# A change to a kernel

A Trainium2 kernel in raw Bass. Each change is traced through the code before it is run; then its result is given, and at the end why.

## The inputs

From the reference program:

~~~python
kernel_name = 'mk_hybrid_d1_jaxref_r4_208a9e'
~~~

The reference program's inputs, by name, type and shape:

~~~text
L0_attn_a_x: float32 [4, 2048, 256]
L0_attn_a_w_qkv: float32 [256, 768]
L0_attn_a_w_proj: float32 [256, 256]
L0_attn_a_b_proj: float32 [256]
L0_attn_b_Wq: float32 [256, 256]
L0_attn_b_Wk: float32 [256, 256]
L0_attn_b_Wv: float32 [256, 256]
L0_attn_b_Wo: float32 [256, 256]
L0_ffn_CB: float32 [256, 256]
L0_ffn_SCB: float32 [256]
L0_ffn_bias: float32 [256]
~~~

## The kernel

This version passes the check below. Parts that the changes do not touch are left out, as marked.

~~~python
from contextlib import ExitStack, contextmanager
import numpy as np
import concourse.bass as bass
from concourse import mybir
F32 = mybir.dt.float32
BF16 = mybir.dt.bfloat16
F32R = mybir.dt.float32r
ALU = mybir.AluOpType
ACT = mybir.ActivationFunctionType
AX = mybir.AxisListType.X
P = 128
B, S, C = 4, 2048, 256
H, D = 16, 16
HG = 4
NG = H // HG
STEPS = B * NG
KC = C // P
QG = 4
GW = S // QG
TG = GW // P
NT = S // P
WIN = 32
WQ = 64
NW = S // WQ
PAD = WIN
SP_ = S + 2 * PAD
X_RING = 8
A_RING = 4
M_RING = 3
RING = 4
PARTS = 3
ROWS = 6 * D
TOPS = 3 * HG
TOP_ROWS = slice(6 * D, 6 * D + 3 * HG)
VW = D + 1
# ... lines 36 to 38 left out
LOWS = 4
BUFS = 3
# ... lines 41 to 47 left out
def constants():
# ... lines 49 to 57 left out
    first, last = mid & (kk >= WIN), mid & (kk < P + WIN)
    win_q = np.stack([np.concatenate([first, mid], 1), np.concatenate([mid, mid], 1),
                      np.concatenate([mid, last], 1)], 1)
# ... lines 61 to 63 left out
    first, last = mid & (k >= WIN), mid & (k < P - WIN)
    n = GW // WQ
    win_k = np.stack([np.concatenate([first] + [mid] * (n - 1), 1), np.concatenate([mid] * n, 1),
                      np.concatenate([mid] * (n - 1) + [last], 1)], 1)
    win_k = np.where(win_k, 0.0, NEG).astype(f)
    own_top = np.zeros((PARTS, HG, HG, S // 2), np.uint32)
    for j in range(HG):
        own_top[:, j, j] = 0x3F803F80
    idx = np.arange(S, dtype=f)
    scale = (f(1.0) / (np.power(f(10000.0), np.arange(0, D, 2, dtype=f) / f(D)) + np.finfo(f).eps)).astype(f)
    ang = (idx[:, None] * scale[None, :]).astype(f)
    pos = np.stack([np.sin(ang), np.cos(ang)], -1).reshape(S, D).astype(f)
# ... lines 76 to 79 left out
    return {"ident": ident, "causal_kq": causal_kq, "causal_q": causal_q,
            "win_q": np.ascontiguousarray(win_q.reshape(P, -1)), "win_k": np.ascontiguousarray(win_k.reshape(P, -1)),
            "pos_t": pos_t, "own_top": own_top.reshape(TOPS, HG, -1).view(f), "spread": np.ascontiguousarray(spread)}
class Memory:
# ... lines 84 to 89 left out
    def sem(self, name):
        s = self.ctx.enter_context(self.nc.semaphore(f"{self.tag}_{name}", num=self.first_sem + len(self.sems)))
        self.sems.append(s)
        return s
# ... lines 94 to 98 left out
def setup_phase(nc, dram, con, w):
    with ExitStack() as ctx:
        m = Memory(nc, ctx, w["first_sem"], "setup")
        loaded = [m.sem(f"loaded{i}") for i in range(3)]
        cb_scaled, cb_turned, upper_done, done = (m.sem(n) for n in ("cb_scaled", "cb_turned", "upper_done", "done"))
# ... lines 104 to 107 left out
        zeroed, bias_upper, bias_lower, bias_picked = (
            m.sem(n) for n in ("zeroed", "bias_upper", "bias_lower", "bias_picked"))
# ... lines 110 to 114 left out
        loads = [[(full["qkv_a"][:], rows(dram["w_qkv"])), (w["ident"][:], con["ident"])],
# ... lines 116 to 121 left out
        with nc.Block() as block:
# ... lines 123 to 151 left out
            def _(act):
                for name, x, i in splits:
# ... lines 154 to 157 left out
                    act.activation(w[name][:, UPPER], x[:], ACT.Copy).then_inc(upper_done, 1)
                act.wait_ge(loaded[2], 16 * len(loads[2]))
                act.activation(halves[:, UPPER], full_bias[:], ACT.Copy).then_inc(bias_upper, 1)
# ... lines 161 to 167 left out
            def _(pe):
                pe.wait_ge(loaded[0], 16 * len(loads[0]))
                pe.wait_ge(cb_scaled, KC)
                for k in range(KC):
                    for n in range(KC):
                        last = pe.transpose(turned[:, k, n * P:(n + 1) * P], cb[:, n, k * P:(k + 1) * P], w["ident"][:])
                last.then_inc(cb_turned, 1)
        m.barrier_and_clear()
def token_phase(nc, dram, con, w, scr, tag, src, dst, attn, w_proj, b_proj, has_ffn, w_qkv, pos, windows):
# ... lines 177 to 181 left out
    NGR = B * QG
# ... lines 183 to 185 left out
    with ExitStack() as ctx:
# ... lines 187 to 202 left out
        x_in = [m.sem(f"x_in{i}") for i in range(X_RING)]
        x_out = [m.sem(f"x_out{i}") for i in range(X_RING)]
        power_set, ones_set, zeros_set, stats_done = (m.sem(n) for n in ("power_set", "ones_set", "zeros_set", "stats_done"))
        mv_done, var_done, minus_done, rstd_done, shift_done, xn_done, turned, upper_done, halves_done = (
            {k: m.sem(f"{n}_{k}") for k in kinds}
            for n in ("mv_done", "var_done", "minus_done", "rstd_done", "shift_done", "xn_done", "turned", "upper_done", "halves_done"))
        y_done, y_added = m.sem("y_done"), m.sem("y_added")
        if w_proj is not None:
            at = m.sb("at", [P, A_RING, KC, GW])
            inv = m.sb("inv", [P, A_RING, KC, GW])
            inv_in = [m.sem(f"inv_in{i}") for i in range(A_RING)]
            at_in = [m.sem(f"at_in{i}") for i in range(A_RING)]
            last_sums = m.sb("last_sums", [P, 2, HG * S // P])
            sums_in, inverted, inv_out, scaled = (m.sem(n) for n in ("sums_in", "inverted", "inv_out", "scaled"))
        if w_qkv is not None:
# ... lines 218 to 220 left out
            QKB = 2 if w_proj is not None else 4
            qk_bank = [m.ps(f"qk_bank{k}", [P, GW]) for k in range(QKB)]
            v_bank = [m.ps(f"v_bank{k}", [P, 2, C]) for k in range(2)]
            qk_done, hi_done, rest_done, mid_done, low_done = (
                m.sem(n) for n in ("qk_done", "hi_done", "rest_done", "mid_done", "low_done"))
            parts_out = [m.sem(f"parts_out{i}") for i in range(RING)]
            v_done, v_copied = m.sem("v_done"), m.sem("v_copied")
            v_out = [m.sem(f"v_out{i}") for i in range(RING)]
            if pos:
                pos_sb = m.sb("pos", [P, S], F32R)
                spread = m.sb("spread", [P, P], F32R)
                pos_zero, pos_in, pos_set = m.sem("pos_zero"), m.sem("pos_in"), m.sem("pos_set")
                pos_full, spread_full = R[:].rearrange("p r n -> p (r n)"), m.sb("spread_full", [P, P])
            if windows:
                zeros = m.sb("zeros", [PAD, B * H * VW])
                pads_out = m.sem("pads_out")
        LAST_HEADS = slice((STEPS - 1) * HG, STEPS * HG)
        def last_heads(x):
            return x[LAST_HEADS, :].rearrange("h (x c) -> (h x) c", c=HG * S // P)
# ... lines 240 to 248 left out
        with nc.Block() as block:
            @block.sync
            def _(sp):
                def tokens(x, g):
                    return x(g // QG)[:, g % QG * TG:(g % QG + 1) * TG, :]
                v_of = scr["v"].rearrange("s (b c) -> s b c", b=B) if scr else None
                def load_inv(g):
                    for k in range(KC):
                        src = attn["inv"].rearrange("(b k h) s -> b k h s", b=B, k=KC)[
                            g // QG, k, :, g % QG * GW:(g % QG + 1) * GW]
                        sp.dma_start(inv[:, g % A_RING, k, :], src.unsqueeze(1).broadcast_to([H // KC, D, GW])
                                     ).then_inc(inv_in[g % A_RING], 16)
                def load_at(g):
                    cols = slice(g % QG * GW, (g % QG + 1) * GW)
                    sp.dma_start(at[:, g % A_RING], attn["out"].rearrange("(b k h) d s -> b (h d) k s", b=B, k=KC)[
                        g // QG, :, :, cols]).then_inc(at_in[g % A_RING], 16)
                def load_x(g):
                    sp.dma_start(X[:, g % X_RING], tokens(src, g)).then_inc(x_in[g % X_RING], 16)
                for g in range(X_RING):
# ... lines 268 to 273 left out
                    if g == 0 and pos:
                        sp.wait_ge(pos_zero, 2)
                        sp.dma_start(pos_full[0:2 * D], con["pos_t"]).then_inc(pos_in, 16)
                        sp.dma_start(spread_full[0:2 * D], con["spread"]).then_inc(pos_in, 16)
# ... lines 278 to 280 left out
                if windows:
                    sp.wait_ge(zeros_set, 1)
                    for first in (0, PAD + S):
                        sp.dma_start(scr["v"][first:first + PAD], zeros[:]).then_inc(pads_out, 16)
                n_qk = n_v = 0
                for t in range(NGR + max(lag.values()) + 2):
                    g = t - 1
                    if w_proj is not None and 0 <= g < NGR - A_RING:
                        sp.wait_ge(scaled, g + 1)
                        if g + A_RING == (B - 1) * QG:
# ... lines 291 to 310 left out
                    if 0 <= g < NGR:
                        for i in range(4):
                            sp.wait_ge(low_done, n_qk + 1)
                            sp.wait_ge(mid_done, n_qk + 1)
                            sp.wait_ge(hi_done, n_qk + 1)
                            sp.dma_start(
                                scr["qk"][i // 2][g // QG * 2 + i % 2, :, :, :,
                                                  g % QG * GW:(g % QG + 1) * GW].rearrange("h d p s -> (h d) p s"),
# ... lines 319 to 323 left out
                            first = PAD + (g % QG) * GW + i // 2 * 2 * P
                            sp.dma_start(v_of[first:first + 2 * P, g // QG].rearrange("(u p) c -> p u c", p=P),
# ... lines 326 to 335 left out
                if windows:
                    sp.wait_ge(pads_out, 32)
            @block.vector
            def _(dve):
                n_stat = n_qk = 0
                dve.memset(power[:], -0.5).then_inc(power_set, 1)
                if windows:
# ... lines 343 to 348 left out
                for stage, g in slots(["project", "stat_f", "turn_f", "ffn", "turn_q", "qkv_0", "qkv_1", "stat_q"] if w_proj is not None else
# ... lines 350 to 380 left out
                    if stage in ("qkv_0", "qkv_1"):
                        for i in range(2):
# ... lines 383 to 385 left out
                            if n_qk >= RING:
                                dve.wait_ge(mid_done, n_qk - RING + 1)
                                dve.wait_ge(low_done, n_qk - RING + 1)
# ... lines 389 to 392 left out
            def _(pool):
# ... lines 394 to 398 left out
                for stage, g in slots(["rstd_q", "scale_a", "rstd_f", "qkv_0", "qkv_1"]):
# ... lines 400 to 421 left out
                    if stage in ("qkv_0", "qkv_1"):
                        for i in range(2):
# ... lines 424 to 427 left out
                            pool.tensor_tensor(parts[:, n_qk % RING, 2, :], R[:, n_qk % RING, :], parts[:, n_qk % RING, 1, :],
                                               ALU.subtract).then_inc(low_done, 1)
                            n_qk += 1
            @block.scalar
            def _(act):
                n_qk = n_v = 0
                if pos:
                    act.wait_ge(pos_in, 32)
                    act.activation(pos_sb[:], pos_full, ACT.Copy).then_inc(pos_set, 1)
                    act.activation(spread[:], spread_full[:], ACT.Copy).then_inc(pos_set, 1)
                for stage, g in slots(["turn_f", "norm_q", "turn_q", "qkv_0", "qkv_1", "norm_f"] if w_proj is not None else
# ... lines 439 to 449 left out
                    if stage in ("turn_f", "turn_q"):
                        k = stage[-1]
                        for c in range(KC):
# ... lines 453 to 459 left out
                            act.activation(xT[k][:, g % 2, UPPER, c, :], t_bank[c][:], ACT.Copy).then_inc(upper_done[k], 1)
                    if stage in ("qkv_0", "qkv_1"):
                        def hi(n):
# ... lines 463 to 465 left out
                            act.activation(parts[:, n % RING, 0, :], qk_bank[n % QKB][:], ACT.Copy).then_inc(hi_done, 1)
                        def mid(n):
                            act.wait_ge(rest_done, n + 1)
                            act.activation(parts[:, n % RING, 1, :], R[:, n % RING, :], ACT.Copy).then_inc(mid_done, 1)
                        def values():
# ... lines 471 to 476 left out
                            act.activation(v_rows[:, n_v % RING, :, :, 0:D],
                                           v_bank[n_v % 2][:].rearrange("p u (h d) -> p u h d", h=H),
                                           ACT.Copy).then_inc(v_copied, 1)
# ... lines 480 to 490 left out
            def _(pe):
# ... lines 492 to 494 left out
                for stage, g in slots(["project", "turn_f", "ffn", "turn_q", "qkv_0", "qkv_1"] if w_proj is not None else
                                      ["qkv_0", "turn_q", "qkv_1"]):
                    if stage in ("project", "ffn"):
# ... lines 498 to 502 left out
                        for i in range(2):
# ... lines 504 to 506 left out
                            for x in range(2):
                                bank = y_bank[n % 2][:, x, :]
                                rows = slice((2 * i + x) * P, (2 * i + x + 1) * P)
                                if bias:
                                    last = pe.matmul(bank, w["ones"][:], w[bias][:], start=True, stop=False)
                                if stage == "project":
                                    for c in range(KC):
                                        last = pe.matmul(bank, at[:, g % A_RING, c, rows], w[w_proj][:, c, :],
                                                         start=(c == 0 and not bias), stop=(c == KC - 1))
                                else:
                                    for p, (c, x_half, w_half) in enumerate(PRODUCTS):
                                        last = pe.matmul(bank, xT["f"][:, g % 2, x_half, c, rows], w["ffn"][:, w_half, c, :],
                                                         start=(p == 0 and not bias), stop=(p == len(PRODUCTS) - 1))
                            last.then_inc(y_done, 1)
                    if stage in ("turn_f", "turn_q"):
# ... lines 522 to 524 left out
                        if n:
                            before, gb = t_uses[n - 1]
                            pe.wait_ge(halves_done[before[-1]], KC * (gb + 1))
                        for c in range(KC):
                            for i in range(TG):
                                last = pe.transpose(t_bank[c][:, i * P:(i + 1) * P],
                                                    xn[k][:, g % 2, i, c * P:(c + 1) * P], w["ident"][:])
                            last.then_inc(turned[k], 1)
                    if stage in ("qkv_0", "qkv_1"):
                        pe.wait_ge(halves_done["q"], KC * (g + 1))
                        for i in (0, 1) if stage == "qkv_0" else (2, 3):
                            if n_qk >= QKB:
                                pe.wait_ge(rest_done, n_qk - QKB + 1)
                            if pos:
                                pe.matmul(qk_bank[n_qk % QKB][:], spread[:], pos_sb[:, g % QG * GW:(g % QG + 1) * GW],
                                          start=True, stop=False)
                            for p, (c, x_half, w_half) in enumerate(PRODUCTS):
                                last = pe.matmul(qk_bank[n_qk % QKB][:], w[w_qkv][:, w_half, c, i * P:(i + 1) * P],
                                                 xT["q"][:, g % 2, x_half, c, :], start=(p == 0 and not pos),
                                                 stop=(p == len(PRODUCTS) - 1))
                            last.then_inc(qk_done, 1)
                            n_qk += 1
                            if i % 2:
                                if n_v >= 2:
                                    pe.wait_ge(v_copied, n_v - 1)
                                for x in range(2):
                                    rows = slice((i // 2 * 2 + x) * P, (i // 2 * 2 + x + 1) * P)
                                    for p, (c, x_half, w_half) in enumerate(PRODUCTS):
                                        last = pe.matmul(v_bank[n_v % 2][:, x, :], xT["q"][:, g % 2, x_half, c, rows],
                                                         w[w_qkv][:, w_half, c, 2 * C:3 * C], start=(p == 0),
                                                         stop=(p == len(PRODUCTS) - 1))
                                last.then_inc(v_done, 1)
                                n_v += 1
        m.barrier_and_clear()
def attention_phase(nc, con, w, scr, tag, windows, score_scale):
    KW = P + 2 * WIN
    QT = NT
    if windows:
        units = [(g, None, None, 0) for g in range(QG)]
    else:
        units = []
        for g in range(QG):
            full, diag = list(range(TG * g)), list(range(TG * g, TG * (g + 1)))
            if full:
                diag.append(diag.pop(0))
            for i in range(max(len(full), TG)):
                units += [(g, kb, kb, max(0, kb - TG * g) * P) for x in (full, diag) for kb in x[i:i + 1]]
    U = len(units)
    last_unit = {g: max(u for u in range(U) if units[u][0] == g) for g in range(QG)}
    if windows:
        jobs = [(g, j, t, 0, 2 * KW, 1) for g in range(QG) for t in range(g * TG, (g + 1) * TG, 2) for j in range(HG)]
    else:
        jobs = []
        for t in range(QT):
            g, own = t // TG, (t % TG + 1) * P
            heads = min(HG, 1 << (GW // own).bit_length() - 1)
            jobs += [(g, j, t, c, GW, 1) for c in range(g) for j in range(HG)]
            jobs += [(g, j, t, g, own, heads) for j in range(0, HG, heads)]
    weight = [sum(GW - x[3] for x in units[:u + 1]) for u in range(U)]
    cols = [sum(x[4] * x[5] for x in jobs[:i + 1]) for i in range(len(jobs))]
    unit_of = [min(u for u in range(U) if cols[i] * weight[-1] <= weight[u] * cols[-1] + 1) for i in range(len(jobs))]
    jobs_at = [[i for i in range(len(jobs)) if unit_of[i] == u] for u in range(U)]
    group_jobs = [sum(1 for x in jobs if x[0] <= g) for g in range(QG)]
    LEAD = U - 1 if windows else U // 2
    INVERT_AT = (2, 0) if windows else (1, U // 2)
    turn_at = [unit_of[group_jobs[g] - 1] + (1 if windows else 2) for g in range(QG)]
    with ExitStack() as ctx:
        m = Memory(nc, ctx, w["first_sem"], tag)
        QA = m.sb("QA", [P, BUFS, HG, SP_], BF16)
        KA = m.sb("KA", [P, BUFS, HG, SP_], BF16)
        VT = NW if windows else NT
        V_LOADS = VT // NT
        V_BUFS = 1 if windows else 2
        OUTS = HG + 1
        V = m.sb("V", [P, V_BUFS, VT, H, VW])
        probs = m.sb("probs", [P, 2, HG, GW])
        o_sb = m.sb("o_sb", [P, 2, 2 * GW])
        part = m.sb("part", [P, HG, QT, QG])
        top = m.sb("top", [P, 2, HG, TG])
        neg = m.sb("neg", [P, TG, HG])
        rest = m.sb("rest", [P, TG, HG])
        top_parts = m.sb("top_parts", [P, 2, TG, PARTS, HG], BF16)
        low = m.sb("low", [P, LOWS, GW], BF16)
        if windows:
            mask_f = probs[:, 0, 0:3, :].rearrange("p a n -> p (a n)")
            mask_k = m.sb("mask_k", [P, 3, GW], BF16)
            mask_q = m.sb("mask_q", [P, 3, 2 * KW])
        else:
            mask_f = probs[:, 0, 0, 0:P]
            mask_k = m.sb("mask_k", [P, P], BF16)
            mask_q = m.sb("mask_q", [P, GW])
        junk = m.sb("junk", [P, 2, GW], BF16)
        step_sums = m.sb("step_sums", [P, 2, HG * S // P])
        s_bank = m.ps("s_bank", [P, 2, 2, GW])
        m_bank = [m.ps(f"m_bank{i}", [P, GW]) for i in range(M_RING)]
# ... lines 620 to 626 stand in the diff
        low_in = m.sem("low_in")
        out_done = [m.sem(f"out_done{i}") for i in range(2)]
        s_done, exp_done, pv_done = m.sem("s_done"), m.sem("exp_done"), m.sem("pv_done")
        m_done, m_free, top_done = m.sem("m_done"), m.sem("m_free"), m.sem("top_done")
        neg_done, split_1, split_2, split_3, split_4, top_turned, low_done = (
            m.sem(n) for n in ("neg_done", "split_1", "split_2", "split_3", "split_4", "top_turned", "low_done"))
        o_copied = m.sem("o_copied")
        EARLY = S // 2 + P
        def load(queue, step, buf, arrived, operands=(0, 1), first=0, end=S):
            for which in operands:
                blocks, dst = ((Q_BLOCKS, QA), (K_BLOCKS, KA))[which]
                for i, part in enumerate(blocks):
                    src = scr["qk"][which].rearrange("o h d p s -> (o h) d p s")[step * HG:(step + 1) * HG, :, part, first:end]
                    queue.dma_start(dst[BLOCK_ROWS[i], buf, :, PAD + first:PAD + end],
                                    src.rearrange("j d s -> d j s")).then_inc(arrived, 16)
        def load_v(sp, batch, g):
            src = scr["v"].rearrange("s (b c) -> s b c", b=B)[:, batch]
            if batch:
                sp.wait_ge(v_in[g], 16 * V_LOADS * batch)
            tiles = VT // QG
            for i, first in enumerate((0, WQ) if windows else (PAD,)):
                dst = V[:, batch % V_BUFS, g * tiles + i:(g + 1) * tiles:V_LOADS]
                first += g * GW
                sp.dma_start(dst.rearrange("p u h c -> p u (h c)"),
                             src[first:first + GW].rearrange("(u p) c -> p u c", p=P)).then_inc(v_in[g], 16)
        def next_values(n):
            v = n - LEAD - 1
            if windows:
                return [(v // U // NG + 1, v % U, v + 1)] if 0 <= v < (STEPS - NG) * U and v // U % NG == NG - 1 else []
            return [(v // U // NG + 1, g, v // U * U) for g in range(QG)
                    ] if 0 <= v < (STEPS - NG) * U and v % (NG * U) == 0 else []
        def slots():
            return [(n, (n - LEAD) // U, (n - LEAD) % U) for n in range(STEPS * U + LEAD + 2)]
        def exp_at(k):
            return 0 <= k < STEPS
        def turned_in(n):
            return [(k, g) for k in range(STEPS) for g in range(QG) if k * U + turn_at[g] == n]
        def copied_in(n):
            return [(k, g) for k in range(STEPS) for g in range(QG) if k * U + LEAD + last_unit[g] + 1 == n]
        def arrivals(k):
            return k // BUFS + 1
        order = []
        for n, k, u in slots():
            todo = [(n // U, "job", i) for i in jobs_at[n % U]] if n < STEPS * U else []
# ... lines 671 to 677 stand in the diff
            for j in range(HG):
                if exp_at(k):
                    order.append((k, "scores", (u, j)))
# ... lines 681 to 688 stand in the diff
        for n, x in enumerate(ring):
            reads_before[n] = reads_before.get(n - 1, {"job": 0, "turn_top": 0}) | {
                x[1]: reads_before.get(n - 1, {"job": 0, "turn_top": 0})[x[1]] + 1}
        def bank_of(*use):
            return m_bank[place[use] % M_RING]
        def wait_bank(pe, *use):
            n = place[use] - M_RING
            if n >= 0:
                what = ring[n][1]
                pe.wait_ge({"job": m_free, "turn_top": low_done}[what], reads_before[n][what])
        with nc.Block() as block:
            @block.sync
            def _(sp):
                def step_heads(x, k):
                    return x[k * HG:(k + 1) * HG, :].rearrange("h (x c) -> (h x) c", c=HG * S // P)
                def store_inverse(k):
                    sp.wait_ge(inverted, k + 1)
                    sp.dma_start(step_heads(scr["inv"], k), step_sums[:, 1]).then_inc(inv_out, 16)
                load(sp, 0, 0, qk_first, (0,), end=EARLY)
# ... lines 708 to 720 stand in the diff
                            sp.wait_ge(pv_done, done)
                        load_v(sp, batch, g)
                    if u == 0 and 0 < k < STEPS:
                        sp.wait_ge(s_done, 2 * k * U)
                    if u < 2 and 0 <= k < STEPS - 2:
                        load(sp, k + 2, (k + 2) % BUFS, qk_in[(k + 2) % BUFS], operands=(u,))
# ... lines 727 to 732 stand in the diff
                        if g % 2:
                            sp.wait_ge(o_copied, k * QG + g + 1)
                            cols = slice((g - 1) * GW, (g + 1) * GW)
                            half = g // 2
                            for j in range(HG):
                                sp.dma_start(scr["out"][k * HG + j, :, cols],
                                    o_sb[32 * j:32 * j + D, half, :]).then_inc(out_done[half], 16)
                            sp.dma_start(scr["sums"][k * HG:(k + 1) * HG, cols],
# ... lines 741 to 747 stand in the diff
                n_half = n_pv = 0
                def scores(k, u, j):
                    nonlocal n_half
                    g, kb, _, off = units[u]
                    buf = k % BUFS
                    if j == 0 and u == last_unit.get(g - 1, -1) + 1:
# ... lines 754 to 760 stand in the diff
                    if windows:
                        v = 0 if g == 0 else 2 if g == QG - 1 else 1
                        pe.matmul(bank, w["ident_b"][:], mask_k[:, v, :], start=True, stop=False)
                        for n in range(GW // WQ):
                            q0 = g * GW + n * WQ
                            last = pe.matmul(bank[:, n * WQ:(n + 1) * WQ], KA[0:ROWS + TOPS, buf, j, q0:q0 + P],
                                             QA[0:ROWS + TOPS, buf, j, PAD + q0:PAD + q0 + WQ],
                                             start=False, stop=(n == GW // WQ - 1))
                    else:
                        diag = kb >= TG * g
                        last = pe.matmul(bank[:, off:GW], KA[0:ROWS + TOPS, buf, j, PAD + kb * P:PAD + (kb + 1) * P],
                                         QA[0:ROWS + TOPS, buf, j, PAD + g * GW + off:PAD + (g + 1) * GW],
                                         start=True, stop=not diag)
                        if diag:
                            last = pe.matmul(bank[:, off:off + P], w["ident_b"][:], mask_k[:],
                                             start=False, stop=True)
                    if j % 2:
                        last.then_inc(s_done, 1)
                        n_half += 1
                def values(k, u):
                    nonlocal n_pv
                    g, kb, _, off = units[u]
                    buf = k // NG % V_BUFS
                    first = u == last_unit.get(g - 1, -1) + 1
                    pe.wait_ge(exp_done, 2 * n_pv + 2)
                    if first and k % NG == 0:
                        pe.wait_ge(v_in[g], 16 * V_LOADS * (k // NG + 1))
                    if first and not k * QG + g:
                        pe.wait_ge(o_set, 1)
                    if first and k * QG + g:
                        pe.wait_ge(o_copied, k * QG + g)
                    if windows:
                        for n in range(GW // WQ):
                            for j in range(HG):
                                last = pe.matmul(o_bank[32 * j:32 * j + VW, n * WQ:(n + 1) * WQ],
                                                 V[:, buf, g * (GW // WQ) + n, k % NG * HG + j, :],
                                                 probs[:, n_pv % 2, j, n * WQ:(n + 1) * WQ], start=True, stop=True)
                    else:
                        for j in range(HG):
                            last = pe.matmul(o_bank[32 * j:32 * j + VW, off:GW], V[:, buf, kb, k % NG * HG + j, :],
                                             probs[:, n_pv % 2, j, off:GW], start=first, stop=(u == last_unit[g]))
                    last.then_inc(pv_done, 1)
                    n_pv += 1
                def maxima(k, i):
                    g, j, t, c, n, heads = jobs[i]
                    buf = k % BUFS
                    if i == 0 and not k:
                        pe.wait_ge(pads_set, 4)
                    if i == 0 and not k:
                        pe.wait_ge(qk_first, 16 * ROW_LOADS)
                    if i == (group_jobs[1] if not k else 0):
                        pe.wait_ge(qk_in[buf], 16 * ROW_LOADS * arrivals(k))
                    wait_bank(pe, k, "job", i)
                    bank = bank_of(k, "job", i)
                    q_tile = lambda t, j=j: QA[0:ROWS, buf, j, PAD + t * P:PAD + (t + 1) * P]
                    if windows:
                        for x in range(2):
                            last = pe.matmul(bank[:, x * KW:(x + 1) * KW], q_tile(t + x),
                                             KA[0:ROWS, buf, j, (t + x) * P:(t + x) * P + KW], start=True, stop=True)
                    else:
                        for h in range(heads):
                            last = pe.matmul(bank[:, h * n:(h + 1) * n], q_tile(t, j + h),
                                             KA[0:ROWS, buf, j + h, PAD + c * GW:PAD + c * GW + n], start=True, stop=True)
                    last.then_inc(m_done, 1)
                for k, what, x in order:
                    if what == "scores":
                        scores(k, *x)
                    elif what == "values":
                        values(k, x)
                    elif what == "job":
                        maxima(k, x)
                    else:
                        wait_bank(pe, k, what, x)
                        n = k * QG + x
                        pe.wait_ge(split_4, n + 1)
                        for t in range(TG):
                            last = pe.matmul(bank_of(k, what, x)[TOP_ROWS, t * P:(t + 1) * P],
                                             top_parts[:, n % 2, t].rearrange("p r j -> p (r j)"), w["ident_b"][:],
                                             start=True, stop=True)
                        last.then_inc(top_turned, 1)
            @block.scalar
            def _(act):
                load(act, 0, 0, qk_first, (1,), end=EARLY)
                load(act, 0, 0, qk_in[0], (1,), first=EARLY)
                act.dma_start(mask_f, con["win_k" if windows else "causal_kq"]).then_inc(mask_k_in, 16)
                act.wait_ge(mask_k_in, 16)
# ... lines 847 to 852 stand in the diff
                        off = units[u][3]
                        for half in range(2):
                            act.wait_ge(s_done, n_half + 1)
                            if n_pv >= 2 and half == 0:
                                act.wait_ge(pv_done, n_pv - 1)
                            act.activation(probs[:, n_pv % 2, 2 * half:2 * half + 2, off:GW],
                                           s_bank[:, n_half % 2, :, off:GW], ACT.Exp,
# ... lines 860 to 879 stand in the diff
                dve.memset(part[:], LOWEST).then_inc(part_set, 1)
                dve.memset(o_bank[:], 0.0).then_inc(o_set, 1)
                dve.wait_ge(part_set, 1)
                dve.wait_ge(mask_q_in, 16)
                def invert(k):
                    dve.wait_ge(sums_in, 16 * (k + 1))
                    if k:
                        dve.wait_ge(inv_out, 16 * k)
                    dve.reciprocal(step_sums[:, 1], step_sums[:, 0]).then_inc(inverted, 1)
                for k in range(STEPS):
                    for u in range(U):
                        if u == INVERT_AT[1] and k >= INVERT_AT[0] + 1:
                            invert(k - INVERT_AT[0] - 1)
                        for i in jobs_at[u]:
                            g, j, t, c, n, heads = jobs[i]
                            bank = bank_of(k, "job", i)
                            dve.wait_ge(m_done, n_job + 1)
                            if windows:
                                v = 0 if t == 0 else 2 if t == QT - 2 else 1
                                if k and i == (group_jobs[g - 1] if g else 0):
                                    dve.wait_ge(neg_done, (k - 1) * QG + g + 1)
                                if n_job >= 2:
                                    dve.wait_ge(m_free, n_job - 1)
                                for x in range(2):
                                    ins = dve.tensor_tensor_reduce(
                                        junk[:, n_job % 2, x * KW:(x + 1) * KW], bank[:, x * KW:(x + 1) * KW],
                                        mask_q[:, v, x * KW:(x + 1) * KW], 1.0, LOWEST, ALU.add, ALU.max,
                                        part[:, j, t + x, 0:1])
                            elif c == t // TG:
                                if n_job >= 2:
                                    dve.wait_ge(m_free, n_job - 1)
                                for h in range(heads):
                                    ins = dve.tensor_tensor_reduce(
                                        junk[:, n_job % 2, h * n:(h + 1) * n], bank[:, h * n:(h + 1) * n],
                                        mask_q[:, GW - n:GW], 1.0, LOWEST, ALU.add, ALU.max, part[:, j + h, t, c:c + 1])
                            else:
                                ins = dve.tensor_reduce(part[:, j, t, c:c + 1], bank[:, 0:n], AX, ALU.max)
                            ins.then_inc(m_free, 1)
                            n_job += 1
                            if not windows and group_jobs[g] == i + 1:
                                dve.wait_ge(m_free, n_job)
                                if n_top >= 2:
                                    dve.wait_ge(neg_done, n_top - 1)
                                dve.tensor_reduce(top[:, n_top % 2], part[:, :, g * TG:(g + 1) * TG, :], AX,
                                                  ALU.max).then_inc(top_done, 1)
                                n_top += 1
                for k in range(STEPS - INVERT_AT[0] - 1, STEPS - 1):
                    invert(k)
            @block.gpsimd
            def _(pool):
                for X in (QA, KA):
                    pool.memset(X[:, :, :, 0:PAD], 0.0).then_inc(pads_set, 1)
                    pool.memset(X[:, :, :, PAD + S:SP_], 0.0).then_inc(pads_set, 1)
                pool.wait_ge(pads_set, 4)
                def place(n):
                    pool.wait_ge(low_done, n + 1)
# ... lines 936 to 942 stand in the diff
                        pool.wait_ge(m_free, k * len(jobs) + group_jobs[g])
                        largest = part[:, :, g * TG:(g + 1) * TG, 0]
                    else:
                        pool.wait_ge(top_done, n + 1)
                        largest = top[:, n % 2]
                    if n >= 2:
                        pool.wait_ge(top_turned, n - 1)
# ... lines 950 to 956 stand in the diff
                    pool.wait_ge(split_1, n + 1)
                    pool.tensor_tensor(rest[:], neg[:], half[:, :, 0], ALU.subtract).then_inc(split_2, 1)
                    pool.wait_ge(split_2, n + 1)
# ... lines 960 to 966 stand in the diff
        def sb(name, shape, dt=F32):
            return ctx.enter_context(nc.sbuf_tensor(name, shape, dt))
        with nc.semaphore("lowest_free") as lowest:
            first_sem = lowest.num
        w = {"first_sem": first_sem, **{n: sb(n, [P, 2, KC, 3 * C], F32R) for n in ("qkv_a", "qkv_b")},
             "ffn": sb("ffn", [P, 2, KC, C], F32R), **{n: sb(n, [P, KC, C]) for n in ("proj_a", "proj_b")},
             **{n: sb(n, [P, C], F32R) for n in ("b_proj", "b_ffn")}, "ones": sb("ones", [P, P], F32R),
             "ident": sb("ident", [P, P]), "ident_b": sb("ident_b", [P, P], BF16)}
        x2 = nc.dram_tensor("x2", (B, S, C), F32, kind="Internal").ap()
        qk = [nc.dram_tensor(n, (B * 2, H // 2, D, PARTS, S), BF16, kind="Internal").ap() for n in ("q_parts", "k_parts")]
        v = nc.dram_tensor("values", (SP_, B * H * VW), F32, kind="Internal").ap()
        attn = {"out": nc.dram_tensor("attn_out", (B * H, D, S), F32, kind="Internal").ap(),
                **{n: nc.dram_tensor(f"attn_{n}", (B * H, S), F32, kind="Internal").ap() for n in ("sums", "inv")}}
        def rows(x):
            return lambda b: x[b].rearrange("(t p) c -> p t c", p=P)
        setup_phase(nc, dram, con, w)
        token_phase(nc, dram, con, w, {"qk": qk, "v": v}, "first", rows(dram["x"]), None, None, None, None, False,
                    "qkv_a", False, True)
        attention_phase(nc, con, w, {"qk": qk, "v": v, **attn}, "window", True, D ** -0.5)
        token_phase(nc, dram, con, w, {"qk": qk, "v": v}, "middle", rows(dram["x"]), rows(x2), attn, "proj_a", "b_proj",
                    True, "qkv_b", True, False)
        attention_phase(nc, con, w, {"qk": qk, "v": v, **attn}, "causal", False, C ** -0.5)
        token_phase(nc, dram, con, w, None, "last", rows(x2), rows(out), attn, "proj_b", None, True, None, False, False)
_INS = {"x": "L0_attn_a_x", "w_qkv": "L0_attn_a_w_qkv", "w_proj": "L0_attn_a_w_proj", "b_proj": "L0_attn_a_b_proj",
        "Wq": "L0_attn_b_Wq", "Wk": "L0_attn_b_Wk", "Wv": "L0_attn_b_Wv", "Wo": "L0_attn_b_Wo",
        "CB": "L0_ffn_CB", "SCB": "L0_ffn_SCB", "b_ffn": "L0_ffn_bias"}
def kernel(**inputs):
    import numpy as _np
    import concourse.bacc as _bacc
    from concourse import mybir as _mybir
    from concourse.bass_utils import run_bass_kernel_spmd as _run
    nc = _bacc.Bacc("TRN2", target_bir_lowering=False, num_devices=1)
    arrays, dram, con = {}, {}, {}
    for short, name in _INS.items():
        a = _np.ascontiguousarray(inputs[name])
        arrays[f"in_{short}"] = a
        dram[short] = nc.dram_tensor(f"in_{short}", a.shape, _mybir.dt.from_np(a.dtype), kind="ExternalInput").ap()
    for name, a in constants().items():
        arrays[f"const_{name}"] = a
        con[name] = nc.dram_tensor(f"const_{name}", a.shape, _mybir.dt.from_np(a.dtype), kind="ExternalInput").ap()
    out = nc.dram_tensor("out_dram", (B, S, C), F32, kind="ExternalOutput").ap()
    program(nc, dram, con, out)
    r = _run(nc, [arrays], core_ids=[0])
    return r.results[0]["out_dram"]
~~~

## The check

Each version is built for the chip and then run in the instruction-level simulator with its race detector on. The run must end, and the outputs must be finite and agree with the reference within bounds. A version can fail by a data race, a semaphore race, a deadlock, NaN or inf, wrong values, a read of memory that it has not written, or a refusal by the build. The simulator fills memory that was never written with NaN and refuses most reads of bytes that still belong to an earlier tile. The race detector takes semaphore waits and drains, with what follows from them, as order. Queue order serves between TensorE's matmuls and transposes, except in the row-tile case below; on another engine it does not order a compute instruction's write after an earlier compute instruction's read, whatever the distance. It also counts as data races, when nothing orders them, two engines on one PSUM bank and 32-partition quadrant, reads included; two matmuls from different row tiles of one tiling mode into one bank and quadrant; and two Pool instructions in which different Q7 cores both read or both write the same 16 partitions, the cores being counted from each operand's start partition. A wait on an engine's compute instruction covers its earlier compute instructions. Most reads of SBUF or PSUM bytes last written under another tensor's name are refused, padding included.

## Change 1, to the kernel above

~~~diff
--- before.py
+++ after.py
@@ -620,7 +620,7 @@
         o_bank = m.ps("o_bank", [P, GW])
         part_set, o_set, mask_set, mask_q_in, mask_k_in, pads_set, qk_first = (
             m.sem(n) for n in ("part_set", "o_set", "mask_set", "mask_q_in", "mask_k_in", "pads_set", "qk_first"))
-        own_in = m.sem("own_in")
+        own_in = [m.sem(f"own_in{k}") for k in range(BUFS)]
         sums_in, inverted, inv_out = m.sem("sums_in"), m.sem("inverted"), m.sem("inv_out")
         qk_in = [m.sem(f"qk_in{k}") for k in range(BUFS)]
         v_in = [m.sem(f"v_in{g}") for g in range(QG)]
@@ -671,7 +671,7 @@
             after = min(2, (len(todo) + 1) // 2) if k >= 0 else 0
             before = len(todo) - after
             if windows:
-                upto = [1, 2, 3, 5] if k >= 0 else [2, 4, 6, 8]
+                upto = [1, 2, 4, 6] if k >= 0 else [2, 4, 6, 8]
                 before = min(upto[-1], len(todo))
             else:
                 upto = [0, (before + 1) // 2, (before + 1) // 2, before]
@@ -681,8 +681,8 @@
                 order += todo[upto[j - 1] if j else 0:upto[j]]
             if 0 <= n - LEAD - 1 < STEPS * U:
                 order.append(((n - LEAD - 1) // U, "values", (n - LEAD - 1) % U))
-            order += todo[before:]
-            order += [(x, "turn_top", g) for x, g in turned_in(n)]
+            turns = [(x, "turn_top", g) for x, g in turned_in(n)]
+            order += turns + todo[before:] if windows else todo[before:] + turns
         ring = [x for x in order if x[1] in ("job", "turn_top")]
         place = {x: n for n, x in enumerate(ring)}
         reads_before = {}
@@ -708,13 +708,16 @@
                 sp.dma_start(mask_q[:].rearrange("p a n -> p (a n)") if windows else mask_q[:],
                              con["win_q" if windows else "causal_q"]).then_inc(mask_q_in, 16)
                 load(sp, 0, 0, qk_in[0], (0,), first=EARLY)
-                for buf in range(BUFS):
-                    sp.dma_start(KA[TOP_ROWS, buf, :, PAD:PAD + S], con["own_top"].bitcast(BF16)).then_inc(own_in, 16)
+                def load_own(buf):
+                    sp.dma_start(KA[TOP_ROWS, buf, :, PAD:PAD + S], con["own_top"].bitcast(BF16)).then_inc(own_in[buf], 16)
+                load_own(0)
                 load_v(sp, 0, 0)
                 sp.wait_ge(qk_in[0], 16 * ROW_LOADS)
                 load(sp, 1, 1, qk_in[1])
+                load_own(1)
                 for g in range(1, QG):
                     load_v(sp, 0, g)
+                load_own(2)
                 for n, k, u in slots():
                     for batch, g, done in next_values(n):
                         if done:
@@ -727,6 +730,8 @@
                     for k, g in copied_in(n):
                         if k >= 2 and g == 1:
                             store_inverse(k - 2)
+                        if k == STEPS - 1 and g == QG - 1:
+                            store_inverse(k - 1)
                         if k and g == 1:
                             sp.wait_ge(out_done[1], 16 * OUTS * k)
                             sp.dma_start(step_sums[:, 0], step_heads(scr["sums"], k - 1)).then_inc(sums_in, 16)
@@ -741,7 +746,6 @@
                                          o_sb[D:P:32, half, :]).then_inc(out_done[half], 16)
                 for i in range(2):
                     sp.wait_ge(out_done[i], 16 * OUTS * STEPS)
-                store_inverse(STEPS - 2)
                 sp.wait_ge(inv_out, 16 * (STEPS - 1))
             @block.tensor
             def _(pe):
@@ -754,7 +758,8 @@
                         pe.wait_ge(low_in, k * QG + g + 1)
                     if j == 0 and u == 0 and not k:
                         pe.wait_ge(mask_set, 1)
-                        pe.wait_ge(own_in, 16 * BUFS)
+                    if j == 0 and u == 0 and k < BUFS:
+                        pe.wait_ge(own_in[k], 16)
                     if n_half >= 2 and j % 2 == 0:
                         pe.wait_ge(exp_done, n_half - 1)
                     bank = s_bank[:, n_half % 2, j % 2, :]
@@ -847,6 +852,22 @@
                 act.activation(mask_k[:].rearrange("p a n -> p (a n)") if windows else mask_k[:],
                                mask_f, ACT.Copy).then_inc(mask_set, 1)
                 act.wait_ge(mask_set, 1)
+                def copy_out(slot):
+                    for k, g in copied_in(slot):
+                        n = k * QG + g
+                        act.wait_ge(pv_done, k * U + last_unit[g] + 1)
+                        if n >= 4:
+                            act.wait_ge(out_done[n // 2 % 2], 16 * OUTS * (n // 4))
+                        act.activation(o_sb[:, n // 2 % 2, n % 2 * GW:(n % 2 + 1) * GW], o_bank[:],
+                                       ACT.Copy).then_inc(o_copied, 1)
+                def copy_low(slot):
+                    for k, g in turned_in(slot):
+                        n = k * QG + g
+                        act.wait_ge(top_turned, n + 1)
+                        if n >= LOWS:
+                            act.wait_ge(low_in, n - LOWS + 1)
+                        act.activation(low[TOP_ROWS, n % LOWS, :], bank_of(k, "turn_top", g)[TOP_ROWS, :],
+                                       ACT.Copy).then_inc(low_done, 1)
                 n_half = n_pv = 0
                 for slot, k, u in slots():
                     if exp_at(k):
@@ -860,20 +881,12 @@
                                            scale=score_scale).then_inc(exp_done, 1)
                             n_half += 1
                         n_pv += 1
-                    for k, g in copied_in(slot):
-                        n = k * QG + g
-                        act.wait_ge(pv_done, k * U + last_unit[g] + 1)
-                        if n >= 4:
-                            act.wait_ge(out_done[n // 2 % 2], 16 * OUTS * (n // 4))
-                        act.activation(o_sb[:, n // 2 % 2, n % 2 * GW:(n % 2 + 1) * GW], o_bank[:],
-                                       ACT.Copy).then_inc(o_copied, 1)
-                    for k, g in turned_in(slot):
-                        n = k * QG + g
-                        act.wait_ge(top_turned, n + 1)
-                        if n >= LOWS:
-                            act.wait_ge(low_in, n - LOWS + 1)
-                        act.activation(low[TOP_ROWS, n % LOWS, :], bank_of(k, "turn_top", g)[TOP_ROWS, :],
-                                       ACT.Copy).then_inc(low_done, 1)
+                    if windows:
+                        copy_low(slot)
+                        copy_out(slot)
+                    else:
+                        copy_out(slot)
+                        copy_low(slot)
             @block.vector
             def _(dve):
                 n_job = n_top = 0
@@ -936,7 +949,13 @@
                     pool.tensor_copy(QA[TOP_ROWS, n // QG % BUFS, :, PAD + n % QG * GW:PAD + (n % QG + 1) * GW],
                                      low[TOP_ROWS, n % LOWS, :].unsqueeze(1).broadcast_to([TOPS, HG, GW])
                                      ).then_inc(low_in, 1)
-                for n in range(QG * STEPS):
+                last = QG * STEPS
+                for n in range(last + 1):
+                    if n == last:
+                        if windows:
+                            pool.wait_ge(low_in, n - 1)
+                            place(n - 1)
+                        break
                     half = top_parts[:, n % 2]
                     k, g = n // QG, n % QG
                     if windows:
@@ -950,7 +969,8 @@
                     if n:
                         pool.wait_ge(split_2, n)
                         pool.wait_ge(split_4, n)
-                        pool.wait_ge(low_in, n)
+                    if n > (1 if windows else 0):
+                        pool.wait_ge(low_in, n - 1 if windows else n)
                     pool.tensor_scalar(neg[:], largest.rearrange("p j t -> p t j"), -1.0, None, ALU.mult).then_inc(neg_done, 1)
                     pool.wait_ge(neg_done, n + 1)
                     pool.tensor_copy(half[:, :, 0], neg[:]).then_inc(split_1, 1)
@@ -960,7 +980,11 @@
                     pool.tensor_copy(half[:, :, 1], rest[:]).then_inc(split_3, 1)
                     pool.wait_ge(split_3, n + 1)
                     pool.tensor_tensor(half[:, :, 2], rest[:], half[:, :, 1], ALU.subtract).then_inc(split_4, 1)
-                    place(n)
+                    if not windows:
+                        place(n)
+                    elif n:
+                        pool.wait_ge(split_4, n + 1)
+                        place(n - 1)
         m.barrier_and_clear()
 def program(nc, dram, con, out):
     with ExitStack() as ctx:
~~~

### Trace

1. Hunks in order.
   - `own_in` becomes three semaphores.
   - The windows `upto` becomes [1, 2, 4, 6].
   - In windows, `turn_top` comes before the slot's leftover jobs (ring over `m_bank`).
   - The `own_top` loads into `KA` rows 96-107 are spread out on SP.
   - `store_inverse(STEPS - 2)` moves into the slot loop, and its copy at the tail is removed.
   - PE waits `own_in[k]` for k < 3.
   - ACT copies become `copy_out` and `copy_low`, with low first in windows.
   - Pool delays `place` by one group in windows, with changed `low_in` and `split_4` waits and one extra pass.

2. Windows numbers. U=4 and LEAD=3. There are 32 jobs, 8 per unit, and `group_jobs` is 8, 16, 24, 32. `turn_at[g]` = g+1. With N = 4k+g, jobs N stand in slot N, turn N in slot N+1, scores N in slot N+3, and values N and the output copy in slot N+4. Slots run 0..68.

3. Is any job dropped or issued twice by `upto`?
   - With k >= 0, `before = min(6, 8)` = 6. The slices are 0:1, 1:2, 2:4 and 4:6, and `todo[6:]` gives the last two.
   - In slots 0-2, k is -1, `upto[-1]` is 8, and the tail is empty.
   - From slot 64, `todo` is empty and every slice is empty.
   - Job order is unchanged, so DVE's `m_done, n_job + 1` still matches its `bank_of`.
   - `order += turns + todo[before:] if windows else todo[before:] + turns` parses as one conditional. The causal branch keeps the old order.

4. Do the banks stay ordered after the turn moves? `ring` and `place` are built from the new `order`, and so is `reads_before`.
   - Take slot 5. Turn 4 at ring place p is followed by jobs 6 and 7 at p+1 and p+2. The next slot's job 0 at p+3 reuses the bank.
   - That job 0 waits `low_done` at `reads_before[p]["turn_top"]` = 5, which is ACT's copy for N=4.
   - The turn itself waits `m_free` for the job at p-3.
   - DVE reads only the two other banks meanwhile. No PSUM overlap results.

5. `own_in`: `load_own(0)`, `(1)` and `(2)` each add 16 to their own semaphore. PE waits `own_in[k], 16` at u=0, j=0 for k = 0, 1, 2.
   - Could something read rows 96-107 earlier? Maxima read `KA[0:ROWS]`, rows 0-95. Scores of step k read buffer k%3 only, so buffer 1 is first read at k=1.
   - Later steps reuse the same constant rows. Pads at columns 0:PAD and PAD+S: are Pool memsets, disjoint from the DMA, and PE waits `pads_set, 4`.
   - Every increment is awaited before the barrier. Two extra semaphores are small against the 256 on the core, of which some are reserved.
   - The full 16 is awaited on a semaphore that one DMA owns, as the Trainium skill's DMA page requires.

6. `store_inverse(14)` now runs at k=15, g=3, slot 67 in windows. It waits `inverted, 15`. Can it deadlock SP, since the g=3 output store comes after it?
   - Windows DVE runs invert(0..12) in the loop, then invert(13) and invert(14). Invert(14) waits `sums_in, 240` and `inv_out, 224`.
   - The sums load for step 14 and `store_inverse(13)` were both issued at k=15, g=1, slot 65.
   - That load waits `out_done[1], 16 * OUTS * 15`, met by stores of steps 0..14. Nothing in this chain depends on the step-15 g=3 store.
   - Causal runs invert(0..13) in the loop and invert(14) after it, with the same chain. The (15, 3) copy slot is 16U+LEAD, inside the range ending at 16U+LEAD+1.
   - The stores number 15, and the tail wait `inv_out, 240` matches. The sums load that overwrites `step_sums[:, 0]` still follows `inverted, 14`.

7. ACT order in windows. `copy_low` in slot n waits `top_turned, n`, from turn n-1, which PE issues in slot n after values n-4. `copy_out` waits `pv_done` of those same values. PE needs neither before reaching its turn.
   - PE's next values wait `o_copied`, produced in slot n.
   - For slot 67 no turn exists and `copy_low` is empty.
   - `low` reuse waits `low_in, n - 3`, which covers place(n-4). `o_sb` keeps its `out_done` wait. These close.

8. Pool, windows. Run the iterations.
   - n=0: neg through split_4, no place.
   - n=1: no `low_in` wait. After `split_4, 2`, place(0) waits `low_done, 1` and gives `low_in` 1.
   - n=2: `top_turned, 1` and `low_in, 1`, then place(1).
   - n=30: `low_in, 29`, covering place(28). Then place(29).
   - n=63: `low_in, 62`, then place(62), count 63.
   - n=64: `low_in, 63`, place(63), which waits `low_done, 64`, then break. The total is 64, as PE's last wait asks.

9. Does the Q7 core split make place race with its neighbours? `place` starts at partition 96, while neg, rest and top_parts start at 0, so different cores touch partitions 96-111.
   - Formerly `low_done, n + 1` implied split_4 of n through the turn. Now `low_done, n` implies only the previous split_4.
   - The added `pool.wait_ge(split_4, n + 1)` supplies the missing order.
   - Before the next neg, `low_in, n - 1` covers the latest place. Before place(63), `low_in, 63` covers place(62), and the split_4 64 wait was already taken in iteration 63.
   - The `split_2` and `split_4` waits still protect `neg` and `rest`. `top_turned, n - 1` protects `top_parts`.

10. Does the delay create a cycle?
   - Scores n-3 in slot n wait `low_in, n - 2`, meaning place(n-3), inside iteration n-2. That needs jobs n-2 (slot n-2), and turn n-3 with its ACT copy (slot n-2).
   - For slot 3, place(0) needs jobs 1 and copy_low in slot 1, both earlier.
   - Turn n-1 in slot n needs iteration n-1. Its jobs are in slot n-1, its `top_turned, n - 2` is from slot n-2, and its `low_in, n - 2` is the same place(n-3).
   - Turn 63 in slot 64 needs iteration 63's split_4, which comes before place(62). The copy in slot 64 frees place(63), and scores 63 stand in slot 66.
   - DVE's job N waits `neg_done, N - 3`, iteration N-4. Every edge points to an earlier slot.

11. Is `QA` rows 96-107 overwritten under a reader? place(N) writes buffer k%3, last read by scores N-12. Its `low_done` follows ACT's exps of slot N+1, which waited `s_done` for scores N-2. MATMULs complete in program order, so N-12 is covered. The loads are guarded as before by `s_done, 2 * k * U`.

12. Causal Pool: `if n > 0` waits `low_in, n`, place(n) follows split_4, and the extra pass breaks at once. Its `low_done, n + 1` implies split_4 through `top_turned`. The sequence equals the old one.

13. Weighing: no fault was found. The riskiest access is place(n-1) right behind split_4 of group n on different Q7 cores, closed by `pool.wait_ge(split_4, n + 1)`, with `low_in, n - 1` on its far side. The forecast is a pass, with residual doubt over the block of lines left out.

Verdict before the run: it passes the check (chance of passing: 90 in 100).

### Result

The version passed the check. It also gave the right result on a Trainium2 chip.

## Why change 1 passed

A near version failed with a data race:

~~~text
RaceCondition: Serialization hazard (Pool instruction with Q7 core 6 reading SBUF partitions 96-111 then Pool instruction with Q7 core 0 reading SBUF partitions 96-111): the earlier instruction is Pool instruction #150 and engine Pool is only synchronized with Pool instructions through #149 when the current instruction issues; two Q7 cores both reading, or both writing, the same 16 SBUF partitions at the same time can corrupt data and hang the Pool engine (seen on trn2 hardware). Make the Pool engine wait for the earlier instruction's completion before it issues the current one.
Earlier instruction:
[cut]
~~~

From that version to this one:

~~~diff
--- before.py
+++ after.py
@@ -954,4 +954,5 @@
                     if n == last:
                         if windows:
+                            pool.wait_ge(low_in, n - 1)
                             place(n - 1)
                         break
@@ -983,4 +984,5 @@
                         place(n)
                     elif n:
+                        pool.wait_ge(split_4, n + 1)
                         place(n - 1)
         m.barrier_and_clear()
~~~

It could most easily have broken at the delayed `place(n - 1)`. Its copy reads `low[TOP_ROWS, ...]`, which starts at partition 96, so Q7 core 0 serves 96-111. The split instructions start at partition 0, so core 6 serves those partitions. The check forbids two Pool instructions in which different cores read the same 16 partitions with nothing ordering them, and the message says this was seen on trn2 hardware.

Before the change, `place(n)` waited `low_done, n + 1`. That followed turn n, which waits `split_4, n + 1`, so all of group n's splits were done. The delayed call waits only `low_done, n`, which implies only group n-1's split_4. `pool.wait_ge(split_4, n + 1)` restores the order.

The near version lacked that line. Its message names core 6 reading, then core 0 reading, with Pool synchronized through #149 but not #150. The pair is likely the split_4 subtraction, which reads `rest` and `half[:, :, 1]`, followed by the copy in `place(n - 1)`; the cut message does not name them.

The other added line, `pool.wait_ge(low_in, n - 1)` before the last `place`, does not fit this message: both copies there start at partition 96 and use the same core. What it prevents alone is not run.

The trace in hindsight. The forecast was right. Step 9 decided it: it found the start-96 against start-0 core split and the `split_4, n + 1` wait. One false step, 10: "Every edge points to an earlier slot". The `copy_low` of group n-1 in slot n waits for turn n-1, which PE issues in that same slot n, as step 7 says; PE issues the turn without needing that copy first, so no cycle follows. The other numbers recount correctly: `inverted, 15`, `sums_in, 240`, `inv_out, 224` and 64 places. The pass settles step 13's doubt over left-out lines for the check, and the chip run gave the right result.

To carry over. When a Pool instruction whose operand starts at another partition is moved to an earlier group's semaphore, check that some wait still covers the Pool instruction just before it, since different Q7 cores may serve the same 16 partitions.
